# A change to a kernel

A Trainium2 kernel in raw Bass. Each change is traced through the code before it is run; then its result is given, and at the end why.

## The inputs

From the reference program:

~~~python
kernel_name = 'mk_metaformer_d1_conv_nhwc768_r2_e43b19'
~~~

The reference program's inputs, by name, type and shape:

~~~text
x: float32 [4, 32, 32, 384]
L0_conv_in_proj_w: float32 [384, 384]
L0_conv_conv_w: float32 [192, 1, 3, 3]
L0_conv_conv_b: float32 [192]
L0_conv_x_proj_w: float32 [4, 56, 192]
L0_conv_dt_projs_w: float32 [4, 192, 24]
L0_conv_dt_projs_b: float32 [4, 192]
L0_conv_A_logs: float32 [768, 16]
L0_conv_Ds: float32 [768]
L0_conv_out_norm_g: float32 [192]
L0_conv_out_norm_b: float32 [192]
L0_conv_out_proj_w: float32 [384, 192]
L0_ffn_Wg: float32 [8, 384]
L0_ffn_bg: float32 [8]
L0_ffn_W1: float32 [8, 469, 384]
L0_ffn_W2: float32 [8, 469, 384]
L0_ffn_W3: float32 [8, 384, 469]
~~~

## The kernel

This version passes the check below. Parts that the changes do not touch are left out, as marked.

~~~python
from contextlib import ExitStack
import concourse.bass as bass
from concourse import mybir
F32 = mybir.dt.float32
BF16 = mybir.dt.bfloat16
I32 = mybir.dt.int32
U32 = mybir.dt.uint32
ALU = mybir.AluOpType
ACT = mybir.ActivationFunctionType
AX_X = mybir.AxisListType.X
P = 128
NB, HH, WW, DM = 4, 32, 32, 384
L = HH * WW
DI, NS, R, ND = 192, 16, 24, 4
PAIRS = NB // 2
CG = 3
KC = DM // P
TT = L // P
HALF = 512
NE, F = 8, 469
FC = 4
TOK = NB * L
TILES = TOK // P
NT = TILES + NE
PW = WW + 2
U = 4
KORDER = (0, 2, 1, 3)
PREP = (2, 3, 0, 1)
ROW = DM + 2
MEAN, RSTD = DM, DM + 1
MAX_LOG = 80.5
F_LAST = F - (FC - 1) * P
def build(nc, x, w_in, conv_w, conv_b, w_xd, w_dt, bias_row, a_log, d_skip, ln_g, ln_b, w_out,
          w_gate, b_gate, w1, w2, w3, sel, ident_d, half_ones, tri_d, out):
    ctx = ExitStack()
    with ctx:
        def sb(name, shape, dt=F32):
            return ctx.enter_context(nc.sbuf_tensor(name, shape, dt))
        def sem(name):
            return ctx.enter_context(nc.semaphore(name))
        def sems(*ns):
            return [sem(n) for n in ns]
        z_dram = nc.dram_tensor("z_dram", [P, CG * L], F32, kind="Internal").ap()
        step_dram = nc.dram_tensor("step_dram", [2, 2, P, CG * L], F32, kind="Internal").ap()
        t_dram = nc.dram_tensor("t_dram", [TOK, ROW], F32, kind="Internal").ap()
        ident = sb("ident", [P, P])
# ... lines 47 to 50 left out
        one = sb("one", [P, 1])
        small_in = sb("small_in", [P, 16, 6])
        mv_in = sb("mv_in", [P, 16, 2])
        rstd_in = sb("rstd_in", [P, 16])
# ... lines 55 to 62 left out
        ARENA = 51400
        arena = sb("arena", [P, ARENA])
        top = [0]
        def carve(n):
            at = top[0]
            top[0] += n
            assert top[0] <= ARENA, top[0]
            return arena[:, at:at + n]
        GL = CG * L
        g3 = lambda ap: ap.rearrange("p (j l) -> p j l", j=CG)
        X = [carve(GL) for _ in range(U)]
# ... lines 74 to 87 left out
        A = carve(ND * CG * NS).rearrange("p (k j n) -> p k j n", k=ND, j=CG)
# ... lines 89 to 98 left out
        xin = [X[b].rearrange("p (t c) -> p t c", t=TT) for b in range(2)]
# ... lines 100 to 109 left out
        E = [X[1], X[2]]
# ... lines 111 to 167 left out
        hid = [carve(F) for _ in range(2)]
        hidT = [carve(FC * P).rearrange("p (k m) -> p k m", k=FC) for _ in range(2)]
        yo = [carve(DM) for _ in range(2)]
        first_rows = sb("first_rows", [P, 4], U32)
        move = sb("move", [P, 4, 2], U32)
        gap = sb("gap", [P, 4])
        psum = ctx.enter_context(nc.psum_tensor("psum", [P, 8, HALF], F32))
        bank = [psum[:, i, :] for i in range(8)]
        Y3 = psum[:, 0:6, :].rearrange("p (j h) n -> p j (h n)", j=CG)
        V3 = [psum[:, 2 + 2 * j:4 + 2 * j, :].rearrange("p h n -> p (h n)") for j in range(CG)]
        s_const, s_setup, s_vset, s_alog = sems("const_loaded", "setup_done", "dve_setup", "a_log_clamped")
        s_x = sems("x_loaded_0", "x_loaded_1")
        s_var, s_std, s_xn, s_xTps, s_xT, s_win, s_proj, s_xh, s_z, s_zst, s_pad, s_conv, s_xc, s_xcr = sems(
            "var_ready", "std_ready", "xn_ready", "xT_in_psum", "xT_ready", "win_loaded", "proj_in_psum",
            "xh_ready", "z_ready", "z_stored", "pad_cleared", "conv_done", "xc_columns_ready",
            "xc_rows_ready")
        (s_wprep, s_xdps, s_xd, s_hi, s_split, s_vps, s_abs, s_e, s_ln, s_u, s_vread, s_relu, s_delta,
         s_delta_v, s_du) = sems(
            "prep_weights", "xd_in_psum", "xd_ready", "hi_ready", "split_ready", "dt_in_psum", "abs_ready",
            "exp_ready", "ln_ready", "one_plus_e_ready", "dt_read", "relu_ready", "delta_of_pool_ready",
            "delta_of_dve_ready", "du_ready")
        s_stack = sems("stack_loaded_0", "stack_loaded_1")
        s_dst = sems("delta_stored_0", "delta_stored_1")
        s_dust = sems("du_stored_0", "du_stored_1")
        s_steps = sems("step_loaded_0", "step_loaded_1")
        s_bcps, s_bc, s_dA, s_dbu, s_scan, s_hc, s_xfree = sems(
            "bc_in_psum", "bc_ready", "dA_ready", "dbu_ready", "scan_done", "hc_ready", "x_slot_free")
        s_yrow, s_skip, s_ysum, s_mean, s_yc, s_sq, s_var2, s_std2, s_yn, s_yg, s_zld, s_yz, s_yzp = sems(
            "y_row_taken", "skip_added", "y_summed", "mean_in_psum", "yc_ready", "sq_ready", "var_in_psum",
            "std2_ready", "yn_ready", "yg_ready", "z_loaded", "yz_ready",
            "yz_of_pool_ready")
        s_xr = sems("x_again_0", "x_again_1")
        s_ops, s_t, s_tv, s_ts, s_cols, s_tn, s_tTps, s_tT, s_gps, s_gate, s_tst = sems(
            "out_in_psum", "t_ready", "t_var_ready", "t_std_ready", "row_columns", "tn_ready",
            "tnT_in_psum", "tnT_ready", "gate_in_psum", "gate_ready", "t_stored")
        s_prod, s_taps, s_vch, s_ach, s_iota = sems(
            "tap_product", "taps_summed", "dve_chain", "act_chain", "iotas_ready")
        s_wl, s_hot, s_cum, s_slot, s_tile, s_num, s_sorted, s_first = sems(
            "expert_weights", "hot_ready", "counts_in_psum", "slots_ready", "tile_of_token", "numbers_ready",
            "order_in_psum", "first_rows_ready")
        s_xs = [sem(f"xs_loaded_{i}") for i in range(4)]
        s_yst = sems("y_tile_stored_0", "y_tile_stored_1")
        s_gap, s_xnn, s_eTps, s_eT, s_h, s_sil, s_hid, s_hTps, s_hT, s_yps, s_yo = sems(
            "gap_written", "tile_normed", "xsT_in_psum", "xsT_ready", "hidden_in_psum", "silu_ready", "hidden_ready",
            "hiddenT_in_psum", "hiddenT_ready", "y_tile_in_psum", "y_tile_ready")
        C_BC, C_DBU, C_SCAN, C_HC, C_X = 2, U, 2 * CG, U, U
        N_CONST = 14
        BY_POOL = CG - 1
        ORDER = (0, BY_POOL, 1)
        GROUPS = 2 * TT // 4
        SN = CG * NS
        steps_of = lambda kk: kk % 2
        block = ctx.enter_context(nc.Block())
        @block.sync
        def _(sp):
            def load_x(p):
                for b in range(2):
                    sp.dma_start(xin[b], x[2 * p + b].rearrange("(t q) c -> q t c", q=P)).then_inc(s_x[b], 16)
                sp.dma_start(win, w_in).then_inc(s_win, 16)
            sp.dma_start(xin[0], x[0].rearrange("(t q) c -> q t c", q=P)).then_inc(s_x[0], 16)
            sp.dma_start(ident[:, :], ident_d).then_inc(s_const, 16)
            sp.dma_start(xin[1], x[1].rearrange("(t q) c -> q t c", q=P)).then_inc(s_x[1], 16)
            sp.dma_start(win, w_in).then_inc(s_win, 16)
            for dst, src in ((mean_w[:, :], half_ones), (tri[:, :], tri_d), (selw[0:96], sel), (A, a_log),
                             (cw, conv_w), (cb, conv_b), (brow, bias_row), (dsk, d_skip), (lng, ln_g),
                             (lnb, ln_b), (wout, w_out), (wg[:, :, :], w_gate),
                             (bg[:, :], b_gate.partition_broadcast(P))):
                sp.dma_start(dst, src).then_inc(s_const, 16)
            for p in range(PAIRS):
                if p:
                    sp.wait_ge(s_ops, 16 * p)
                sp.dma_start(wxd, w_xd).then_inc(s_wprep, 16)
                sp.dma_start(wdt[0:64], w_dt).then_inc(s_wprep, 16)
# ... lines 241 to 245 left out
                def store_steps(i):
                    sp.wait_ge(s_delta, CG * ((ND - 1) * p + i + 1))
                    sp.dma_start(step_dram[i, 0], delta[i]).then_inc(s_dst[i], 16)
                    sp.wait_ge(s_du, CG * (ND * p + i + 1))
                    sp.dma_start(step_dram[i, 1], du[i]).then_inc(s_dust[i], 16)
# ... lines 251 to 257 left out
                for i in range(2):
# ... lines 259 to 262 left out
                    sp.dma_start(du[i], step_dram[i, 1]).then_inc(s_steps[i], 16)
                if p + 1 < PAIRS:
                    sp.wait_ge(s_xfree, ND * NS * (p + 1) - 2 + C_X)
                    load_x(p + 1)
                sp.wait_ge(s_xfree, ND * NS * (p + 1) + C_X)
                def x_again(b):
                    sp.dma_start(row_of[:, :, b, 0:DM],
                                 x[2 * p + b].rearrange("(t q) c -> q t c", q=P)).then_inc(s_xr[b], 16)
# ... lines 271 to 275 left out
                if p + 1 == PAIRS:
                    sp.wait_ge(s_var2, 2 * PAIRS)
                    for k in range(KC):
                        sp.dma_start(W1[:, k, :], w1[k]).then_inc(s_wl, 16)
                for g in range(GROUPS):
# ... lines 281 to 285 left out
                    if p + 1 == PAIRS and g < KC:
                        sp.dma_start(W2[:, g, :], w2[g]).then_inc(s_wl, 16)
            sp.wait_ge(s_ops, 16 * PAIRS)
            for k in range(FC):
                sp.dma_start(W3[:, k, :], w3[k]).then_inc(s_wl, 16)
            sp.wait_ge(s_wl, 16 * (2 * KC + FC))
        @block.gpsimd
        def _(g):
# ... lines 294 to 298 left out
            g.iota(lane[:, :], [[0, 1]], base=1, channel_multiplier=1, allow_small_or_imprecise_dtypes=True)\
             .then_inc(s_iota, 1)
            for p in range(PAIRS):
                if p:
                    g.memset(padf, 0.0).then_inc(s_pad, 1)
# ... lines 304 to 308 left out
                for i, kk in enumerate(PREP):
                    if i >= 2:
                        g.wait_ge(s_dust[i % 2], 16 * (p + 1))
                    for j in range(CG):
# ... lines 313 to 319 left out
                        else:
                            g.wait_ge(s_delta_v, CG * p + j + 1)
                        g.tensor_tensor(du3[i % 2][:, j, :], d, (xc3 if kk < 2 else xcT3)[:, j, :], ALU.mult)\
                         .then_inc(s_du, 1)
                for kk in range(ND):
                    c = ND * p + kk
                    with g.Fori(0, NS // U) as i:
                        for u in range(U):
                            n = i * U + u
                            g.wait_ge(s_bc, n * 4 + (c * 4 * NS + 4 + C_BC))
                            g.wait_ge(s_scan, n * CG + (c * SN + CG + C_SCAN))
                            g.tensor_tensor(X3[u], X3[u], Cs[u][:, None, :].to_broadcast([P, CG, L]), ALU.mult)\
                             .then_inc(s_hc, 1)
                g.wait_ge(s_zld, 16 * (p + 1))
                for h in range(2):
                    cs = slice(h * HALF, (h + 1) * HALF)
                    g.wait_ge(s_yg, 2 * CG * p + CG * h + 1)
                    for b in range(2):
                        src = slice(64 * b, 64 * b + 64)
                        ins = g.tensor_tensor(yz3[0:64, b, cs], y3[src, 0, cs], g3(z2)[src, 0, cs], ALU.mult)
                    ins.then_inc(s_yzp, 1)
            g.wait_ge(s_ops, 16 * PAIRS)
            small_ok = dict(allow_small_or_imprecise_dtypes=True)
            g.iota(iota_n, [[1, NT]], base=0, channel_multiplier=0, **small_ok).then_inc(s_iota, 1)
            g.iota(rev, [[-1, NE]], base=NE, channel_multiplier=0, **small_ok).then_inc(s_iota, 1)
            g.iota(iota_m, [[1, P]], base=0, channel_multiplier=0, **small_ok).then_inc(s_iota, 1)
            g.iota(block_no, [[2 * TT, PAIRS], [1, TT], [TT, 2]], base=0, channel_multiplier=0, **small_ok)\
             .then_inc(s_iota, 1)
            g.wait_ge(s_iota, 5)
            g.wait_ge(s_tile, 1)
            g.tensor_tensor(number_of[:, :, 0, :], in_tile, block_no[:, :, None].to_broadcast([P, TILES, NT]),
                            ALU.mult).then_inc(s_num, 1)
            g.wait_ge(s_tst, 16 * 2 * GROUPS * PAIRS)
            g.wait_ge(s_first, 1)
            def load_rows(k, rows):
                g.indirect_dma_start(xs[k], None, t_dram, bass.IndirectOffsetOnAxis(rows, 0)).then_inc(s_xs[k], 16)
            for k in range(4):
                load_rows(k, first_rows[:, k:k + 1])
            def store_rows(n, k, more):
                g.wait_ge(s_gap, n + 1)
                g.wait_ge(s_yo, n + 1)
                g.tensor_tensor(gap[:, k:k + 1], one[:, :], one[:, :], ALU.mult).then_inc(s_gap, 1)
                g.indirect_dma_start(out, bass.IndirectOffsetOnAxis(move[:, k, 0:1], 0), yo[k % 2], None,
                                     bounds_check=TOK - 1, oob_is_err=False).then_inc(s_yst[k % 2], 16)
                if more:
                    load_rows(k, move[:, k, 1:2])
# ... lines 366 to 373 left out
        def _(a):
            count = [0]
            def own(ins):
                count[0] += 1
                ins.then_inc(s_ach, 1)
                a.wait_ge(s_ach, count[0])
            def norm_std(p, b):
                cols = slice(b * TT, (b + 1) * TT)
                a.wait_ge(s_var, 2 * p + b + 1)
                a.activation(rstd_in[:, cols], rstd_in[:, cols], ACT.Sqrt).then_inc(s_std, 1)
            a.sem_inc(s_bc, C_BC)
            for p in range(PAIRS):
# ... lines 386 to 395 left out
                def xh_out(q):
                    j, h = ORDER[q // 2], q % 2
                    a.wait_ge(s_proj, p * 12 + q + 1)
                    a.activation(pad[:, j, 1 + 16 * h:17 + 16 * h, 1:1 + WW],
                                 bank[2 + q].rearrange("p (h w) -> p h w", w=WW), ACT.Copy).then_inc(s_xh, 1)
                def z_out(q):
                    a.wait_ge(s_proj, p * 12 + 6 + q + 1)
                    j, h = q // 2, q % 2
                    a.activation(zs3[:, j, h * HALF:(h + 1) * HALF], bank[2 + q], ACT.Silu).then_inc(s_z, 1)
                def product(t):
                    src = pad[:, BY_POOL, t // 3:t // 3 + HH, t % 3:t % 3 + WW]
                    if t == 0:
                        a.wait_ge(s_xh, p * 6 + 4)
                        a.activation(acc3[:, BY_POOL, :].rearrange("p (h w) -> p h w", w=WW), src, ACT.Identity,
                                     bias=cb[:, BY_POOL:BY_POOL + 1], scale=cw[:, BY_POOL, 0:1]).then_inc(s_prod, 1)
                        return
                    if t >= 3:
                        a.wait_ge(s_taps, 8 * p + t - 2)
                    a.activation(tap[t % 2].rearrange("p (h w) -> p h w", w=WW), src, ACT.Copy,
                                 scale=cw[:, BY_POOL, t:t + 1]).then_inc(s_prod, 1)
                a.wait_ge(s_pad, p + 1)
                if p == 0:
                    a.wait_ge(s_const, 16 * N_CONST)
                for q in range(4):
                    xh_out(q)
# ... lines 421 to 448 left out
                def xd_out(i):
                    c, par = ND * p + i, i % 2
                    if i >= 2:
                        a.wait_ge(s_vps, 3 * (c - 1))
                        a.wait_ge(s_split, c - 1)
                        a.wait_ge(s_stack[par], 96 * (2 * p + 1))
                    for h in range(2):
                        cs = slice(h * HALF, (h + 1) * HALF)
                        a.wait_ge(s_xdps, 2 * c + h + 1)
                        a.activation(xd[par][:, cs], bank[h], ACT.Identity, bias=brow).then_inc(s_xd, 1)
                        a.activation(parts[par][0][64:128, cs], bank[h][64:128, :], ACT.Copy).then_inc(s_hi, 1)
# ... lines 460 to 485 left out
                def copies(kk, n, u):
                    c = ND * p + kk
                    a.wait_ge(s_dbu, n + (c * NS + 1 - U + C_DBU))
                    a.wait_ge(s_hc, n + (c * NS + 1 - U + C_HC))
                    for h in range(2):
                        for q, dst in enumerate((Bs[u], Cs[u])):
                            a.wait_ge(s_bcps, n * 4 + (c * 4 * NS + 2 * h + q + 1))
                            a.activation(dst[:, h * HALF:(h + 1) * HALF], bank[6 + q], ACT.Copy).then_inc(s_bc, 1)
                def exps(kk, n, u):
                    c = ND * p + kk
                    for j in range(CG):
                        a.wait_ge(s_scan, n * CG + (c * SN + j + 1 - 2 * CG + C_SCAN))
                        a.activation(dA3[u % 2][:, j, :], delta3[steps_of(kk)][:, j, :], ACT.Exp,
                                     scale=A[:, KORDER[kk], j, n:n + 1] if isinstance(n, int)
                                     else A[:, KORDER[kk], j, bass.ds(n, 1)]).then_inc(s_dA, 1)
# ... lines 501 to 515 left out
                                a.activation(y3[:, j, :], Y3[:, j, :], ACT.Copy).then_inc(s_yrow, 1)
                    with a.Fori(1, NS // U - 1) as i:
                        for u in range(U):
                            exps(kk, i * U + u, u)
                            copies(kk, i * U + u + 1, (u + 1) % U)
                    for u in range(U):
                        n = NS - U + u
                        exps(kk, n, u)
                        if n + 1 < NS:
                            copies(kk, n + 1, (u + 1) % U)
                        elif kk + 1 < ND:
                            copies(kk + 1, 0, 0)
                for h in range(2):
                    cs = slice(h * HALF, (h + 1) * HALF)
                    a.wait_ge(s_yc, 2 * p + h + 1)
                    a.activation(sq3[:, :, cs], y3[:, :, cs], ACT.Square).then_inc(s_sq, 1)
                for h in range(2):
                    a.wait_ge(s_var2, 2 * p + h + 1)
                    a.activation(std[:, h * HALF:(h + 1) * HALF], bank[2 + h], ACT.Sqrt, bias=eps5[:, :])\
                     .then_inc(s_std2, 1)
                if p + 1 < PAIRS:
                    for b in range(2):
                        norm_std(p + 1, b)
                for h in range(2):
                    cs = slice(h * HALF, (h + 1) * HALF)
# ... lines 541 to 544 left out
                for g in range(GROUPS + 1):
# ... lines 546 to 553 left out
                    if g < GROUPS:
                        a.wait_ge(s_tv, GROUPS * p + g + 1)
                        a.activation(rstd[:, 4 * g:4 * g + 4], rstd[:, 4 * g:4 * g + 4], ACT.Sqrt).then_inc(s_ts, 1)
            def xsT_out(n, u):
                a.wait_ge(s_eTps, n + 1)
                a.activation(xsT[u], bank[0][:, 0:KC * P].rearrange("p (k m) -> p k m", k=KC), ACT.Copy)\
                 .then_inc(s_eT, 1)
            def silu(n, u):
                a.wait_ge(s_h, n * 2 + 1)
                a.activation(act1[u], bank[1 + u][:, 0:F], ACT.Silu).then_inc(s_sil, 1)
# ... lines 564 to 574 left out
        def _(v):
            count = [0]
            def own(ins):
                count[0] += 1
                ins.then_inc(s_vch, 1)
                v.wait_ge(s_vch, count[0])
# ... lines 581 to 584 left out
            v.sem_inc(s_xfree, C_X)
            def norm_stats(p, b):
                rows = range(b * TT, (b + 1) * TT)
                v.wait_ge(s_x[b], 16 * (p + 1))
                for q in rows:
                    ins = v.bn_stats(small_in[:, q, :], xin[b][:, q - b * TT, :])
                own(ins)
                for q in rows:
                    ins = v.bn_aggr(mv_in[:, q, :], small_in[:, q, :])
                own(ins)
                v.tensor_scalar(rstd_in[:, b * TT:(b + 1) * TT], mv_in[:, b * TT:(b + 1) * TT, 1], 1e-6, None,
                                ALU.add).then_inc(s_var, 1)
            def norm_rows(p, b):
                cols = slice(b * TT, (b + 1) * TT)
                v.wait_ge(s_std, 2 * p + b + 1)
                own(v.reciprocal(rstd_in[:, cols], rstd_in[:, cols]))
                for t in range(TT):
                    q = b * TT + t
                    v.tensor_scalar(xin[b][:, t, :], xin[b][:, t, :], mv_in[:, q, 0:1], rstd_in[:, q:q + 1],
                                    ALU.subtract, ALU.mult).then_inc(s_xn, 1)
            for p in range(PAIRS):
                if p == 0:
                    for b in range(2):
                        norm_stats(0, b)
                        norm_rows(0, b)
                if p == 0:
                    v.wait_ge(s_const, 16 * N_CONST)
                    v.tensor_scalar(A, A, MAX_LOG, None, ALU.min).then_inc(s_alog, 1)
                    for k in range(1, ND):
                        own(v.tensor_tensor(dsk[:, 0, :], dsk[:, 0, :], dsk[:, k, :], ALU.add))
                for j in range(CG - 1):
                    v.wait_ge(s_xh, p * 6 + (2 if j == 0 else 6))
                    dst = acc3[:, j, :].rearrange("p (h w) -> p h w", w=WW)
                    for t in range(9):
                        src = pad[:, j, t // 3:t // 3 + HH, t % 3:t % 3 + WW]
                        if t == 0:
                            own(v.tensor_scalar(dst, src, cw[:, j, 0:1], cb[:, j:j + 1], ALU.mult, ALU.add))
                        else:
                            ins = v.scalar_tensor_tensor(dst, src, cw[:, j, t:t + 1], dst, ALU.mult, ALU.add)
                            if t < 8:
                                own(ins)
                    ins.then_inc(s_conv, 1)
                lo = slice(64, 128)
                def split(i):
# ... lines 629 to 634 left out
                    if c:
                        v.wait_ge(s_split, c)
                    own(v.tensor_tensor(res[lo], xd[par][lo], hi, ALU.subtract))
                    own(v.tensor_copy(mid, res[lo]))
                    own(v.tensor_tensor(res[lo], res[lo], mid, ALU.subtract))
                    v.tensor_copy(low, res[lo]).then_inc(s_split, 1)
                split(0)
                v.wait_ge(s_xcr, CG * (p + 1))
                for i in range(ND):
# ... lines 644 to 653 left out
                    for j in range(CG):
# ... lines 655 to 657 left out
                        d = delta3[par][:, j, :]
                        v.tensor_tensor(d, d, u3, ALU.subtract).then_inc(s_relu, 1)
                        if i == ND - 1:
                            v.wait_ge(s_relu, CG * c + j + 1)
# ... lines 662 to 667 left out
                def input_of(kk, n, u):
                    c = ND * p + kk
                    v.wait_ge(s_bc, n * 4 + (c * 4 * NS + 3 + C_BC))
                    v.wait_ge(s_xfree, n + (c * NS + 1 - U + C_X))
                    v.tensor_tensor(X3[u], du3[steps_of(kk)], Bs[u][:, None, :].to_broadcast([P, CG, L]),
                                    ALU.mult).then_inc(s_dbu, 1)
                def scans(kk, n, u):
                    c, step = ND * p + kk, -1 if KORDER[kk] >= 2 else 1
                    v.wait_ge(s_dbu, n + (c * NS + 1 + C_DBU))
                    for j in range(CG):
                        v.wait_ge(s_dA, n * CG + (c * SN + j + 1))
                        v.tensor_tensor_scan(X3[u][:, j, ::step], dA3[u % 2][:, j, ::step],
                                             X3[u][:, j, ::step], 0.0, ALU.mult, ALU.add).then_inc(s_scan, 1)
                def steps_ready(kk):
                    if kk < 2:
                        v.wait_ge(s_du, CG * (ND * p + 3 + kk))
                    else:
                        v.wait_ge(s_steps[kk - 2], 32 * (p + 1))
# ... lines 686 to 701 left out
                for j in range(CG):
                    ins = v.scalar_tensor_tensor(y3[:, j, :], xc3[:, j, :], dsk[:, 0, j:j + 1], y3[:, j, :],
                                                 ALU.mult, ALU.add)
                ins.then_inc(s_skip, 1)
                if p + 1 < PAIRS:
                    norm_stats(p + 1, 0)
                v.wait_ge(s_skip, p + 1)
                v.wait_ge(s_xfree, ND * NS * (p + 1) + C_X)
                for j in range(CG):
                    v.tensor_tensor(y3[:, j, :].rearrange("p (h w) -> p h w", w=WW),
                                    Y3[:, j, :].rearrange("p (w h) -> p h w", w=WW),
                                    y3[:, j, :].rearrange("p (h w) -> p h w", w=WW), ALU.add).then_inc(s_ysum, 1)
                if p + 1 < PAIRS:
                    norm_stats(p + 1, 1)
                for h in range(2):
                    cs = slice(h * HALF, (h + 1) * HALF)
                    v.wait_ge(s_mean, 2 * p + h + 1)
                    v.tensor_tensor(y3[:, :, cs], y3[:, :, cs],
                                    bank[h][:, None, :].to_broadcast([P, CG, HALF]), ALU.subtract)\
                     .then_inc(s_yc, 1)
                def scale(h):
                    cs = slice(h * HALF, (h + 1) * HALF)
                    v.wait_ge(s_std2, 2 * p + h + 1)
                    own(v.reciprocal(std[:, cs], std[:, cs]))
                    v.wait_ge(s_sq, 2 * p + h + 1)
                    v.tensor_tensor(y3[:, :, cs], y3[:, :, cs], std[:, None, cs].to_broadcast([P, CG, HALF]),
                                    ALU.mult).then_inc(s_yn, 1)
                def times_z(h):
                    cs = slice(h * HALF, (h + 1) * HALF)
                    v.wait_ge(s_yg, 2 * CG * p + CG * h + 2)
                    for b in range(2):
                        src = slice(64 * b, 64 * b + 64)
                        v.tensor_tensor(yz3[64:128, b, cs], y3[src, 1, cs], g3(z2)[src, 1, cs], ALU.mult)
                    v.wait_ge(s_yg, 2 * CG * p + CG * h + 3)
                    v.tensor_tensor(yz3[:, 2, cs], y3[:, 2, cs], g3(z2)[:, 2, cs], ALU.mult).then_inc(s_yz, 1)
                scale(0)
                scale(1)
                v.wait_ge(s_zld, 16 * (p + 1))
                times_z(0)
                times_z(1)
                for b in range(2):
                    v.wait_ge(s_xr[b], 16 * (p + 1))
                v.wait_ge(s_yz, 2 * (p + 1))
                v.wait_ge(s_yzp, 2 * (p + 1))
                for g in range(GROUPS):
                    rows, cols = range(4 * g, 4 * g + 4), slice(4 * g, 4 * g + 4)
                    for q in rows:
                        v.wait_ge(s_ops, 16 * p + q + 1)
                        v.tensor_tensor(trow[:, q, 0:DM], bank[4 + q % 4][:, 0:DM], trow[:, q, 0:DM], ALU.add)\
                         .then_inc(s_t, 1)
# ... lines 752 to 756 left out
                        ins = v.bn_aggr(mv[:, q, :], small[:, q, :])
                    own(ins)
                    v.tensor_scalar(rstd[:, cols], mv[:, cols, 1], 1e-5, None, ALU.add).then_inc(s_tv, 1)
                    v.wait_ge(s_ts, GROUPS * p + g + 1)
                    own(v.reciprocal(rstd[:, cols], rstd[:, cols]))
                    for q in rows:
                        if q >= 4:
                            v.wait_ge(s_tTps, 16 * p + q - 3)
                        v.tensor_scalar(tn[q % 4], trow[:, q, 0:DM], mv[:, q, 0:1], rstd[:, q:q + 1],
                                        ALU.subtract, ALU.mult).then_inc(s_tn, 1)
                    v.tensor_copy(trow[:, cols, MEAN], mv[:, cols, 0])
                    v.tensor_copy(trow[:, cols, RSTD], rstd[:, cols]).then_inc(s_cols, 1)
                    if p + 1 < PAIRS:
                        if g in (1, 2):
                            norm_rows(p + 1, g - 1)
                v.wait_ge(s_gps, 16 * (p + 1))
                v.tensor_tensor(gate[:, p * 2 * TT:(p + 1) * 2 * TT, :],
                                bank[2][:, 0:2 * TT * NE].rearrange("p (t e) -> p t e", e=NE),
                                bg[:, None, :].to_broadcast([P, 2 * TT, NE]), ALU.add).then_inc(s_gate, 1)
            v.wait_ge(s_gate, PAIRS)
            v.wait_ge(s_iota, 5)
            E3 = [P, TILES, NE]
            bc = lambda ap: ap[:, None, :].to_broadcast(E3)
            own(v.tensor_reduce(best, gate[:, :, :], AX_X, ALU.max))
            own(v.tensor_tensor(hot, gate[:, :, :], best[:, :, None].to_broadcast(E3), ALU.is_equal))
            own(v.tensor_tensor(hot, hot, bc(rev), ALU.mult))
            own(v.tensor_reduce(best, hot, AX_X, ALU.max))
            v.tensor_tensor(hot, bc(rev), best[:, :, None].to_broadcast(E3), ALU.is_equal).then_inc(s_hot, 1)
# ... lines 785 to 787 left out
            for e in range(NE):
                ins = v.tensor_tensor_scan(pre[:, :, e], ones[:, 0:TILES], totals[:, :, e], 0.0, ALU.mult, ALU.add)
            own(ins)
            own(v.tensor_scalar(cnt, pre[:, TILES - 1, :], float(P - 1), None, ALU.add))
            own(v.tensor_copy(cnt_i, cnt))
            own(v.tensor_scalar(cnt_i, cnt_i, 7, None, ALU.logical_shift_right))
            own(v.tensor_copy(cnt, cnt_i))
            own(v.tensor_tensor_scan(ends, ones[:, 0:NE], cnt, 0.0, ALU.mult, ALU.add))
            own(v.tensor_tensor(base, ends, cnt, ALU.subtract))
            own(v.tensor_scalar(base, base, float(P), None, ALU.mult))
            own(v.tensor_tensor(pre, pre, totals, ALU.subtract))
            own(v.tensor_tensor(pre, pre, inside, ALU.add))
            own(v.tensor_tensor(pre, pre, bc(base), ALU.add))
            own(v.tensor_tensor(pre, pre, hot, ALU.mult))
            own(v.tensor_reduce(slot, pre, AX_X, ALU.add))
            own(v.tensor_copy(slot_i, slot))
            own(v.tensor_scalar(slot_i, slot_i, 7, None, ALU.logical_shift_right))
            own(v.tensor_copy(tile_f, slot_i))
            own(v.scalar_tensor_tensor(place_f, tile_f, float(-P), slot, ALU.mult, ALU.add))
            v.tensor_tensor(in_tile, iota_n[:, None, :].to_broadcast([P, TILES, NT]),
                            tile_f[:, :, None].to_broadcast([P, TILES, NT]), ALU.is_equal).then_inc(s_tile, 1)
            v.tensor_tensor(in_place, iota_m[:, None, :].to_broadcast([P, TILES, P]),
                            place_f[:, :, None].to_broadcast([P, TILES, P]), ALU.is_equal).then_inc(s_num, 1)
            v.wait_ge(s_tile, 1)
            v.tensor_scalar(number_of[:, :, 1, :], in_tile, lane[:, :], None, ALU.mult).then_inc(s_num, 1)
            own(v.tensor_tensor(cmp, iota_n[:, :, None].to_broadcast([P, NT, NE]),
                                ends[:, None, :].to_broadcast([P, NT, NE]), ALU.is_ge))
# ... lines 815 to 826 left out
            def norm(n, k, f):
                v.wait_ge(s_xs[k], f * 16 + 16)
                if not (isinstance(n, int) and n < 2):
                    v.wait_ge(s_eTps, n - 1)
                v.tensor_scalar(xn[k % 2], xs[k][:, 0:DM], xs[k][:, MEAN:MEAN + 1], xs[k][:, RSTD:RSTD + 1],
                                ALU.subtract, ALU.mult).then_inc(s_xnn, 1)
            def gated(n, k):
                u = k % 2
                v.wait_ge(s_sil, n + 1)
                v.wait_ge(s_h, n * 2 + 2)
                v.tensor_tensor(hid[u], act1[u], bank[3 + u][:, 0:F], ALU.mult).then_inc(s_hid, 1)
            def hidT_out(n, k):
                u = k % 2
                v.wait_ge(s_hTps, n + 1)
                v.tensor_copy(hidT[u][:, 0:FC - 1, :],
                              bank[5][:, 0:(FC - 1) * P].rearrange("p (k m) -> p k m", k=FC - 1)).then_inc(s_hT, 1)
                v.tensor_copy(hidT[u][0:F_LAST, FC - 1, :], bank[5][0:F_LAST, (FC - 1) * P:FC * P])\
                 .then_inc(s_hT, 1)
            def y_out(n, k, stored):
                u = k % 2
                v.wait_ge(s_yps, n + 1)
                if stored is not None:
                    v.wait_ge(s_yst[u], stored * 16)
                at = slice(n, n + 1) if isinstance(n, int) else bass.ds(n, 1)
                v.tensor_scalar(move[:, k:k + 1, :], moves[:, at, :], 0.0, None, ALU.add)
                v.tensor_tensor(yo[u], bank[6 + u][:, 0:DM], xs[k][:, 0:DM], ALU.add).then_inc(s_yo, 1)
# ... lines 853 to 864 left out
                    hidT_out(n - 1, (2 + w) % 4)
                    gated(n, (3 + w) % 4)
                    y_out(n - 1, (2 + w) % 4, i * 2 + (2 + w) // 2)
            hidT_out(NT - 2, 2)
            gated(NT - 1, 3)
            y_out(NT - 2, 2, (NT - 2) // 2)
            hidT_out(NT - 1, 3)
            y_out(NT - 1, 3, (NT - 1) // 2)
        @block.tensor
        def _(pe):
            pe.wait_ge(s_setup, 1)
            pe.wait_ge(s_vset, 1)
            pe.wait_ge(s_const, 16 * N_CONST)
            for p in range(PAIRS):
                if p:
                    pe.wait_ge(s_tT, 16 * p)
                for b in range(2):
                    for k in range(KC):
                        for h in range(2):
                            q = (b * KC + k) * 2 + h
                            pe.wait_ge(s_xn, p * 16 + b * TT + 4 * h + 4)
                            if q >= 2:
                                pe.wait_ge(s_xT, p * 12 + q - 1)
                            for t in range(4):
                                ins = pe.transpose(bank[q % 2][:, t * P:(t + 1) * P],
                                                   xin[b][:, h * 4 + t, k * P:(k + 1) * P], ident[:, :])
                            ins.then_inc(s_xTps, 1)
                pe.wait_ge(s_xT, p * 12 + 12)
# ... lines 893 to 908 left out
                def xd_rows(i):
                    kk, c = PREP[i], ND * p + i
                    src = xc3 if kk < 2 else xcT3
                    if i:
                        pe.wait_ge(s_hi, 2 * c)
                    for h in range(2):
                        for w, j in enumerate(ORDER):
                            if h == 0:
                                pe.wait_ge(s_xcr if kk < 2 else s_xc, CG * p + w + 1)
                            ins = pe.matmul(bank[h], wxd[:, KORDER[kk], j, :], src[:, j, h * HALF:(h + 1) * HALF],
                                            start=(w == 0), stop=(w == CG - 1))
                        ins.then_inc(s_xdps, 1)
# ... lines 921 to 936 left out
                def spread(kk, n, halves=(0, 1)):
                    c = ND * p + kk
                    for h in halves:
                        for q, st in enumerate((stackB[kk], stackC[kk])):
                            pe.wait_ge(s_bc, n * 4 + (c * 4 * NS + 2 * h + q - 1 + C_BC))
                            lhs = selw[0:96, n, :] if isinstance(n, int) else \
                                selw[0:96, bass.ds(n, 1), :].rearrange("k o m -> k (o m)")
                            pe.matmul(bank[6 + q], lhs, st[0:96, h * HALF:(h + 1) * HALF],
                                      start=True, stop=True).then_inc(s_bcps, 1)
                def step(kk, n, u, then, last=False):
                    pe.wait_ge(s_hc, n + ((ND * p + kk) * NS + 1 + C_HC))
                    if then:
                        spread(*then, halves=(0,))
                    for j in range(CG):
                        if then and j == 1:
                            spread(*then, halves=(1,))
                        for h in range(2):
                            ins = pe.matmul(Y3[:, j, h * HALF:(h + 1) * HALF], ident[:, :],
                                            X3[u][:, j, h * HALF:(h + 1) * HALF], start=False, stop=last,
                                            skip_group_check=True)
                    ins.then_inc(s_xfree, 1)
                def open_sums():
                    for j in range(CG):
                        for h in range(2):
                            pe.matmul(Y3[:, j, h * HALF:(h + 1) * HALF], zero_mm[0:96, :],
                                      selw[0:96, 0:HALF // P, :].rearrange("k n m -> k (n m)"),
                                      start=True, stop=False, skip_group_check=True)
                pe.wait_ge(s_vread, CG * ND * (p + 1))
                pe.wait_ge(s_hi, 2 * ND * (p + 1))
                pe.wait_ge(s_stack[0], 192 * (p + 1))
                pe.wait_ge(s_stack[1], 192 * (p + 1))
                open_sums()
                for n in range(U):
                    spread(0, n)
                for kk in range(ND):
                    if kk == 2:
                        pe.wait_ge(s_yrow, CG * (p + 1))
                        open_sums()
                    with pe.Fori(0, NS // U - 1) as i:
                        for u in range(U):
                            step(kk, i * U + u, u, (kk, i * U + (u + U)))
                    for u in range(U):
                        n = NS - U + u
                        then = (kk, n + U) if n + U < NS else (kk + 1, n + U - NS) if kk + 1 < ND else None
# ... lines 981 to 993 left out
                def project(q):
                    for w in range(2):
                        if q >= 4:
                            pe.wait_ge(s_t, p * 16 + q + w - 3)
                    tokens = slice(q // 2 * P, (q // 2 + 1) * P)
                    for b in range(2):
                        pe.matmul(bank[4 + (q + b) % 4][:, 0:DM], yz3[:, b, tokens], wout[:, 0, :],
                                  start=True, stop=False)
                    for b in range(2):
                        half = slice(64 * b, 64 * b + 64)
                        pe.matmul(bank[4 + (q + b) % 4][:, 0:DM], yz3[half, 2, tokens], wout[half, 1, :],
                                  start=False, stop=True).then_inc(s_ops, 1)
                def rows_to_channels(q):
                    pe.wait_ge(s_tn, 16 * p + q + 1)
                    if q >= 2:
                        pe.wait_ge(s_tT, 16 * p + q - 1)
                    for k in range(KC):
                        ins = pe.transpose(bank[q % 2][:, k * P:(k + 1) * P], tn[q % 4][:, k * P:(k + 1) * P],
                                           ident[:, :])
                    ins.then_inc(s_tTps, 1)
                def gates(q):
                    pe.wait_ge(s_tT, 16 * p + q + 1)
                    for k in range(KC):
                        ins = pe.matmul(bank[2][:, q * NE:(q + 1) * NE], tnT[q % 2][:, k, :], wg[:, k, :],
                                        start=(k == 0), stop=(k == KC - 1))
                    ins.then_inc(s_gps, 1)
                for g in range(GROUPS + 1):
                    if g < GROUPS:
                        pe.wait_ge(s_yz, 2 * p + g // 2 + 1)
                        pe.wait_ge(s_yzp, 2 * p + g // 2 + 1)
                        project(4 * g)
                        project(4 * g + 2)
# ... lines 1026 to 1044 left out
            def fetch_expert(n, u):
                at = expert_i[0:1, n:n + 1] if isinstance(n, int) else expert_i[0:1, bass.ds(n, 1)]
                pe.reg_load(expert_reg[u], at)
            def expert(u):
                return pe.snap(expert_reg[u], min_val=0, max_val=NE - 1)
            def rows_T(n, u):
                pe.wait_ge(s_xnn, n + 1)
                if not (isinstance(n, int) and n == 0):
                    pe.wait_ge(s_eT, n)
                for k in range(KC):
                    ins = pe.transpose(bank[0][:, k * P:(k + 1) * P], xn[u][:, k * P:(k + 1) * P], ident[:, :])
                ins.then_inc(s_eTps, 1)
            def hidden(w, bk, n, u, e):
                if w is W1:
                    pe.wait_ge(s_eT, n + 1)
                    if not (isinstance(n, int) and n < 2):
                        pe.wait_ge(s_hid, n - 1)
                for k in range(KC):
                    ins = pe.matmul(bk[:, 0:F], xsT[u][:, k, :], w[:, k, bass.ds(e * F, F)],
                                    start=(k == 0), stop=(k == KC - 1))
                ins.then_inc(s_h, 1)
            def hidden_T(n, u):
                pe.wait_ge(s_hid, n + 1)
                if not (isinstance(n, int) and n == 0):
                    pe.wait_ge(s_hT, n * 2)
                for k in range(FC):
                    m = P if k < FC - 1 else F_LAST
                    ins = pe.transpose(bank[5][0:m, k * P:(k + 1) * P], hid[u][:, k * P:k * P + m], ident[:, :])
                ins.then_inc(s_hTps, 1)
            def down(n, u, e):
                pe.wait_ge(s_hT, n * 2 + 2)
                if not (isinstance(n, int) and n < 2):
                    pe.wait_ge(s_yo, n - 1)
                for k in range(FC):
                    m = P if k < FC - 1 else F_LAST
                    ins = pe.matmul(bank[6 + u][:, 0:DM], hidT[u][0:m, k, :], W3[0:m, k, bass.ds(e * DM, DM)],
                                    start=(k == 0), stop=(k == FC - 1))
                ins.then_inc(s_yps, 1)
            def tile_step(n, u, more=True):
                e, e_before = expert(u), expert(1 - u)
                hidden(W1, bank[1 + u], n, u, e)
                hidden_T(n - 1, 1 - u)
                hidden(W2, bank[3 + u], n, u, e)
                if more:
                    fetch_expert(n + 1, 1 - u)
                    rows_T(n + 1, 1 - u)
                down(n - 1, 1 - u, e_before)
# ... lines 1092 to 1105 left out
def kernel(**inputs):
# ... lines 1107 to 1112 left out
    def both(v):
        v = v.reshape((CG, 64) + v.shape[1:])
        v = np.moveaxis(v, 1, 0)
        return np.ascontiguousarray(np.concatenate([v, v], axis=0))
# ... lines 1117 to 1166 left out
    for name, v in arrays.items():
        feed["in_" + name] = v
        aps[name] = nc.dram_tensor("in_" + name, v.shape, mybir.dt.from_np(v.dtype), kind="ExternalInput").ap()
    out = nc.dram_tensor("out_0", (TOK, DM), F32, kind="ExternalOutput").ap()
# ... lines 1171 to 1174 left out
~~~

## The check

Each version is built for the chip and then run in the instruction-level simulator with its race detector on. The run must end, and the outputs must be finite and agree with the reference within bounds. A version can fail by a data race, a semaphore race, a deadlock, NaN or inf, wrong values, a read of memory that it has not written, or a refusal by the build. The simulator fills memory that was never written with NaN and refuses most reads of bytes that still belong to an earlier tile.

## Change 1, to the kernel above

~~~diff
--- before.py
+++ after.py
@@ -177,6 +177,7 @@
         V3 = [psum[:, 2 + 2 * j:4 + 2 * j, :].rearrange("p h n -> p (h n)") for j in range(CG)]
         s_const, s_setup, s_vset, s_alog = sems("const_loaded", "setup_done", "dve_setup", "a_log_clamped")
         s_x = sems("x_loaded_0", "x_loaded_1")
+        s_ident, s_scale = sems("identity_loaded", "input_scale_ready")
         s_var, s_std, s_xn, s_xTps, s_xT, s_win, s_proj, s_xh, s_z, s_zst, s_pad, s_conv, s_xc, s_xcr = sems(
             "var_ready", "std_ready", "xn_ready", "xT_in_psum", "xT_ready", "win_loaded", "proj_in_psum",
             "xh_ready", "z_ready", "z_stored", "pad_cleared", "conv_done", "xc_columns_ready",
@@ -211,7 +212,7 @@
             "gap_written", "tile_normed", "xsT_in_psum", "xsT_ready", "hidden_in_psum", "silu_ready", "hidden_ready",
             "hiddenT_in_psum", "hiddenT_ready", "y_tile_in_psum", "y_tile_ready")
         C_BC, C_DBU, C_SCAN, C_HC, C_X = 2, U, 2 * CG, U, U
-        N_CONST = 14
+        N_CONST = 13
         BY_POOL = CG - 1
         ORDER = (0, BY_POOL, 1)
         GROUPS = 2 * TT // 4
@@ -225,7 +226,7 @@
                     sp.dma_start(xin[b], x[2 * p + b].rearrange("(t q) c -> q t c", q=P)).then_inc(s_x[b], 16)
                 sp.dma_start(win, w_in).then_inc(s_win, 16)
             sp.dma_start(xin[0], x[0].rearrange("(t q) c -> q t c", q=P)).then_inc(s_x[0], 16)
-            sp.dma_start(ident[:, :], ident_d).then_inc(s_const, 16)
+            sp.dma_start(ident[:, :], ident_d).then_inc(s_ident, 16)
             sp.dma_start(xin[1], x[1].rearrange("(t q) c -> q t c", q=P)).then_inc(s_x[1], 16)
             sp.dma_start(win, w_in).then_inc(s_win, 16)
             for dst, src in ((mean_w[:, :], half_ones), (tri[:, :], tri_d), (selw[0:96], sel), (A, a_log),
@@ -338,6 +339,14 @@
                         src = slice(64 * b, 64 * b + 64)
                         ins = g.tensor_tensor(yz3[0:64, b, cs], y3[src, 0, cs], g3(z2)[src, 0, cs], ALU.mult)
                     ins.then_inc(s_yzp, 1)
+                if p + 1 < PAIRS:
+                    g.wait_ge(s_yzp, 2 * (p + 1))
+                    for b in range(2):
+                        g.wait_ge(s_scale, 2 * (p + 1) + b + 1)
+                        for t in range(TT):
+                            q = b * TT + t
+                            g.tensor_scalar(xin[b][:, t, :], xin[b][:, t, :], mv_in[:, q, 0:1], rstd_in[:, q:q + 1],
+                                            ALU.subtract, ALU.mult).then_inc(s_xn, 1)
             g.wait_ge(s_ops, 16 * PAIRS)
             small_ok = dict(allow_small_or_imprecise_dtypes=True)
             g.iota(iota_n, [[1, NT]], base=0, channel_multiplier=0, **small_ok).then_inc(s_iota, 1)
@@ -525,6 +534,7 @@
                             copies(kk, n + 1, (u + 1) % U)
                         elif kk + 1 < ND:
                             copies(kk + 1, 0, 0)
+                a.preload_act_table(ACT.Sqrt)
                 for h in range(2):
                     cs = slice(h * HALF, (h + 1) * HALF)
                     a.wait_ge(s_yc, 2 * p + h + 1)
@@ -594,10 +604,12 @@
                 own(ins)
                 v.tensor_scalar(rstd_in[:, b * TT:(b + 1) * TT], mv_in[:, b * TT:(b + 1) * TT, 1], 1e-6, None,
                                 ALU.add).then_inc(s_var, 1)
-            def norm_rows(p, b):
+            def norm_scale(p, b):
                 cols = slice(b * TT, (b + 1) * TT)
                 v.wait_ge(s_std, 2 * p + b + 1)
-                own(v.reciprocal(rstd_in[:, cols], rstd_in[:, cols]))
+                v.reciprocal(rstd_in[:, cols], rstd_in[:, cols]).then_inc(s_scale, 1)
+            def norm_rows(p, b):
+                v.wait_ge(s_scale, 2 * p + b + 1)
                 for t in range(TT):
                     q = b * TT + t
                     v.tensor_scalar(xin[b][:, t, :], xin[b][:, t, :], mv_in[:, q, 0:1], rstd_in[:, q:q + 1],
@@ -606,6 +618,7 @@
                 if p == 0:
                     for b in range(2):
                         norm_stats(0, b)
+                        norm_scale(0, b)
                         norm_rows(0, b)
                 if p == 0:
                     v.wait_ge(s_const, 16 * N_CONST)
@@ -736,6 +749,9 @@
                     v.tensor_tensor(yz3[:, 2, cs], y3[:, 2, cs], g3(z2)[:, 2, cs], ALU.mult).then_inc(s_yz, 1)
                 scale(0)
                 scale(1)
+                if p + 1 < PAIRS:
+                    for b in range(2):
+                        norm_scale(p + 1, b)
                 v.wait_ge(s_zld, 16 * (p + 1))
                 times_z(0)
                 times_z(1)
@@ -766,9 +782,6 @@
                                         ALU.subtract, ALU.mult).then_inc(s_tn, 1)
                     v.tensor_copy(trow[:, cols, MEAN], mv[:, cols, 0])
                     v.tensor_copy(trow[:, cols, RSTD], rstd[:, cols]).then_inc(s_cols, 1)
-                    if p + 1 < PAIRS:
-                        if g in (1, 2):
-                            norm_rows(p + 1, g - 1)
                 v.wait_ge(s_gps, 16 * (p + 1))
                 v.tensor_tensor(gate[:, p * 2 * TT:(p + 1) * 2 * TT, :],
                                 bank[2][:, 0:2 * TT * NE].rearrange("p (t e) -> p t e", e=NE),
@@ -874,7 +887,7 @@
         def _(pe):
             pe.wait_ge(s_setup, 1)
             pe.wait_ge(s_vset, 1)
-            pe.wait_ge(s_const, 16 * N_CONST)
+            pe.wait_ge(s_ident, 16)
             for p in range(PAIRS):
                 if p:
                     pe.wait_ge(s_tT, 16 * p)
@@ -965,6 +978,8 @@
                 pe.wait_ge(s_hi, 2 * ND * (p + 1))
                 pe.wait_ge(s_stack[0], 192 * (p + 1))
                 pe.wait_ge(s_stack[1], 192 * (p + 1))
+                if p == 0:
+                    pe.wait_ge(s_const, 16 * N_CONST)
                 open_sums()
                 for n in range(U):
                     spread(0, n)
~~~

### Trace

1. Hunks in diff order.
   - Two new semaphores, `s_ident` and `s_scale`.
   - `N_CONST` goes from 14 to 13.
   - The `ident` load increments `s_ident` instead of `s_const`.
   - GpSimd: after the `s_yzp` stores for p+1<PAIRS, it waits on `s_yzp` and `s_scale`, then does 16 `tensor_scalar` on `xin[b]`, reading `mv_in` and `rstd_in` and incrementing `s_xn`.
   - ACT: `a.preload_act_table(ACT.Sqrt)` before the Squares.
   - DVE: `norm_rows` is split into `norm_scale` (reciprocal, `s_scale`) and `norm_rows`. `norm_scale(p+1,b)` sits after `scale(1)`, and the calls at g=1,2 are gone.
   - PE: the opening `s_const` wait becomes `s_ident>=16`. The `s_const` wait moves before `open_sums()` at p==0.

2. Does 13 match the constant loads? The loop lists mean_w, tri, selw, A, cw, cb, brow, dsk, lng, lnb, wout, wg and bg: 13 DMAs, so 208 = 16*13. All waits ask for the full total, so no partial DMA count can meet them. ACT and DVE waits no longer cover `ident`; the printed readers of `ident` are all PE transposes and matmuls, behind `pe.wait_ge(s_ident, 16)`.

3. What does PE read at p=0 before the moved wait? The transposes read `xin` (`s_xn`) and `ident`. `xd_rows` reads `wxd`, which has its own semaphore `s_wprep`. The projection reads `win`, which has `s_win`. The waits on these two are in lines 893 to 908, left out; both weights are reloaded for p=1, when `s_const` says nothing, so those semaphores are the only ones that could cover them. `selw` is first read, in the printed lines, in `open_sums` and `spread`, after the new wait. `mean_w`, `wout`, `wg` and `tri` are used later. `zero_mm` has no DMA among the constants, and the `s_setup` and `s_vset` waits stay at the top.

4. PE now runs ahead of the constants, so ACT can write its xT copies before they have landed. Could that clobber a constant? The constants live through both pairs and p=1 repeats the xT copies, so a shared range would be lost at p=1 in any order. ACT still has `a.wait_ge(s_const, 16 * N_CONST)` before `xh_out(0)`, and DVE has its own before `A`, `dsk` and the convolution.

5. `s_scale` by number. At p=0 `norm_scale(0,0)` gives 1 and `norm_rows(0,0)` waits for 1; for b=1 both are 2. This replaces the `own` wait with a completion wait on the reciprocal, so the same-engine read of `rstd_in` is covered. `norm_scale(1,0)` and `norm_scale(1,1)` give 3 and 4. GpSimd at p=0 waits for 2*1+0+1=3, then 4. PAIRS is 2, so the p=1 trip adds nothing on any side.

6. Can the move of `norm_scale` deadlock? DVE waits for `s_std` 3 and 4 after `scale(1)`. ACT's `norm_std(1,b)` needs `s_var` 3 and 4, from `norm_stats(1,0)` and `norm_stats(1,1)`, both issued on DVE before the `s_yc` step. Ahead of them ACT waits on `s_yc` and `s_var2`. `s_yc` comes from DVE before `scale(0)`, and `s_var2` from PE after the Squares; `s_std2`, which `scale` needs, follows it. Nothing there waits for `s_scale`, `s_yz` or `s_yzp`. GpSimd waits for `s_yzp>=2`, its own two increments, then `s_scale`. No cycle appears.

7. The new GpSimd access: it reads and writes `xin[b]` = `X[b]`. Who wrote and read it before? The DMA fills it after `s_xfree >= 62+C_X`, that is, after steps n=12 (X[0]) and n=13 (X[1]) of the last direction. DVE waits for `s_x[b]>=32` in `norm_stats`, whose `own` waits for the `bn_stats` reads and for the `bn_aggr` writes of `mv_in`. The chain `s_var`, `s_std`, `s_scale` then reaches GpSimd. So data, statistics and reciprocal have landed, and DVE has finished reading. The region was already live from the load to PE's transposes, so an in-place write inside that span meets no other tenant.

8. Later tenants of `X`: `E[0]` is `X[1]`, and `input_of` writes `X3[u]` in p=1. PE's transposes wait for `s_xn` 20, 24, 28 and 32. ACT copies after `s_xTps`, and the `s_proj`, `s_xh` and later chain stands before the exps and DVE inputs. That PE and ACT chain gives DVE the order.

9. `s_xn` has two producers. DVE makes 1 to 16 at p=0 and GpSimd 17 to 32. Can a GpSimd increment meet a p=0 wait? GpSimd starts after `s_scale` 3, which DVE reaches only after the scans of p=0; those depend on PE having passed `s_xn>=16`. The increments are causally separated. Within GpSimd the order is t=0..7 for b=0 then b=1, as the waits expect. Each core keeps to its own partitions in these instructions, so the stale-read warning for consecutive GpSimd instructions in the Trainium skill's "GPSIMD Engine Reference" does not apply. The preceding yz multiplies cross partitions, but they read `y3` and `z2`, and `s_yzp` is waited for as well.

10. Did the removed DVE block carry order for PE? Formerly `s_xn` of p=1 implied DVE past g=2. PE now opens p=1 with `s_tT>=16`, which needs ACT to have copied all 16 transposes and so all 16 `s_tn`; each follows the `s_t` reads of banks 4 to 7. Banks 0 and 1 are therefore free. The DVE read of bank 2 for `gate` came after g=3 and was never implied by `s_xn`; its guard is in left-out lines that the diff does not touch.

11. GpSimd's next instruction is `g.memset(padf, 0.0)` for p=1, only delayed. ACT waits for `s_pad>=2`, and the new work needs nothing from p=1, so the delay blocks nothing.

12. Legality. `tensor_scalar` on GpSimd has SBUF operands only, two fp32 `[P,1]` scalars and no PSUM. The semaphores number about 106 plus 2, under the 256 on the core, of which some are reserved. The preload follows the last Exp. Square is a cheap function, and by the Trainium skill's "ScalarE: Activation LUTs" the back end puts the needed load before activations, so a preload does not alter values. Its builder call is not shown elsewhere, a small unknown.

13. Arithmetic is the same subtract and multiply in fp32, so the routing should not shift. The riskiest new access is GpSimd's in-place write of `xin[b]`; `g.wait_ge(s_scale, 2 * (p + 1) + b + 1)` closes it before, and PE's `s_xn` wait closes it after. No fault is found, and the forecast is a pass.

Verdict before the run: it passes the check (chance of passing: 88 in 100).

### Result

The version passed the check.

## Why change 1 passed

A near version failed with a data race:

~~~text
RaceCondition: Serialization hazard (Pool instruction with Q7 core 0 reading SBUF partitions 64-79 then Pool instruction with Q7 core 4 reading SBUF partitions 64-79): the earlier instruction is Pool instruction #106 and engine Pool is only synchronized with Pool instructions through #102 when the current instruction issues; two Q7 cores both reading, or both writing, the same 16 SBUF partitions at the same time can corrupt data and hang the Pool engine (seen on trn2 hardware). Make the Pool engine wait for the earlier instruction's completion before it issues the current one.
Earlier instruction:
[cut]
~~~

From that version to this one:

~~~diff
--- before.py
+++ after.py
@@ -341,4 +341,5 @@
                     ins.then_inc(s_yzp, 1)
                 if p + 1 < PAIRS:
+                    g.wait_ge(s_yzp, 2 * (p + 1))
                     for b in range(2):
                         g.wait_ge(s_scale, 2 * (p + 1) + b + 1)
~~~

The riskiest point is the handover on the Pool queue from the yz multiplies to the new `tensor_scalar` on `xin[b]`. The last multiply of each half reads `y3[src, 0, cs]` and `g3(z2)[src, 0, cs]` with `src` = 64 to 127. Cores are counted from the operand's start partition, so core 0 reads 64-79. The new instruction starts at partition 0 and spans 128, so core 4 reads 64-79. The tensors differ, but the partitions are the same.

`g.wait_ge(s_yzp, 2 * (p + 1))` keeps this right. `ins.then_inc(s_yzp, 1)` sits on the b=1 multiply of each half. At p=0 the wait for 2 therefore needs both of those to complete. `s_scale` comes from DVE and says nothing about them.

The near version lacks only that line, and its message names core 0, then core 4, both reading 64-79. The pair is likely the last multiply and the first `tensor_scalar`. The rule is the message's: two Q7 cores may not both read, or both write, the same 16 partitions at once.

In the kernel before the change, the next Pool instruction was `g.memset(padf, 0.0)`, which reads nothing. The multiplies write from partition 0, and a memset starting there (`padf` is defined in left-out lines) would keep the same core on each written block.

The trace in hindsight. The forecast was right. Step 9 decided it, but only in part. It cites the `s_yzp` wait, yet clears the crossing multiplies first with "but they read `y3` and `z2`" and adds the wait "as well". Different tensors do not help here: the hazard goes by core and partition, so that wait is the only protection. Step 6 used it only for deadlock, and step 13 named `s_scale` as the closing line. Step 13 claims too much: the `s_scale` wait closes only the data handover from DVE, and the near version kept that wait and still raced on the Pool queue. The other steps hold as far as the printed lines show. Steps 3 and 10 rest partly on left-out lines, and step 12 leaves the preload call open. The pass settles that the builder accepts that call and that the early PE start is clean in the simulator. A run on the chip: not run.

To carry over. When a full-width Pool instruction is added behind Pool instructions whose operands start at another partition, count the cores from each operand's start and require a completion wait between them, even if the tensors differ.
